# A change to a kernel

A Trainium2 kernel in Tile for eight cores. Each change is traced through the code before it is run; then its result is given, and at the end why.

## The inputs

From the reference program:

~~~python
kernel_name = 'mk_adj_preln_d1_adj_r2_6c73da'
_drawn_inputs = setup_float32
def setup_float32(seed: int=0):
    np.random.seed(seed)
    _w = jnp.asarray
    def _rec_inputs():
        import jax
        import jax.numpy as jnp
        _gk = jax.random.key(0)
        x = -0.0005207 + 1.001 * jax.random.normal(jax.random.fold_in(_gk, 1), (16, 512, 128), jnp.float32)
        _a = jax.random.bernoulli(jax.random.fold_in(_gk, 2), 0.03125, (16, 512, 512))
        _a = jnp.logical_or(_a, jnp.swapaxes(_a, -1, -2))
        _a = jnp.logical_or(_a, jnp.eye(512, dtype=bool))
        _af = _a.astype(jnp.float32)
        _af = _af * jax.random.uniform(jax.random.fold_in(_gk, 3), (16, 512, 512), jnp.float32, 0.05, 1)
        adj = _af
        return (x, adj)
    x, adj = _rec_inputs()
    def _L0_gnn_setup():
        import jax, jax.numpy as jnp
        import numpy as np
        B, N, F = (8, 512, 128)
        OUT, REL = (128, 16)
        NADJ = 7
        key = jax.random.key(0)
        k0, k1, k2, k3, k4 = jax.random.split(key, 5)
        features = jax.random.normal(k0, (B, N, F), dtype=jnp.float32)
        A1 = jax.random.uniform(k1, (B, N, N), dtype=jnp.float32)
        A2 = jax.random.uniform(k2, (B, N, N), dtype=jnp.float32)
        W = jax.random.normal(k3, (NADJ, F + REL, OUT), dtype=jnp.float32) * 0.05
        W_edges = jnp.ones((NADJ, REL), dtype=jnp.float32)
        b = jax.random.uniform(k4, (N, OUT), dtype=jnp.float32, minval=-0.05, maxval=0.05)
        return {'features': features, 'A1': A1, 'A2': A2, 'W': W, 'W_edges': W_edges, 'b': b}
    _L0_gnn_all = _L0_gnn_setup()
    _L0_gnn_in = {k: v for k, v in _L0_gnn_all.items() if k in ('W', 'W_edges', 'b')}
    del _L0_gnn_all
    return {'x': x, 'adj': adj, 'L0_gnn_W': _L0_gnn_in['W'], 'L0_gnn_W_edges': _L0_gnn_in['W_edges'], 'L0_gnn_b': _L0_gnn_in['b']}
def setup_float32(seed=0):
    import zlib
    import numpy as np
    out = dict(_drawn_inputs(seed))
    spreads = {'L0_gnn_W_edges': (1.0, 0.2)}
    factors = {'L0_gnn_b': 8.0}
    for name, (base, spread) in spreads.items():
        noise = np.random.default_rng([zlib.crc32(name.encode()), seed]).standard_normal(out[name].shape)
        drawn = base * np.exp(spread * noise) if base else spread * noise
        out[name] = jnp.asarray(drawn.astype(out[name].dtype))
    for name, factor in factors.items():
        out[name] = (out[name] * factor).astype(out[name].dtype)
    return out
def setup_inputs():
    return {k: jnp.asarray(v).astype(jnp.bfloat16) for k, v in setup_float32(0).items()}
~~~

## The kernel

This version passes the check below.

~~~python
import concourse.bass as bass
from concourse import mybir
from concourse.libnrt import (
    PhysicalAddress,
    get_dma_mask_from_physical,
    logical_to_physical_core_id,
)
F32 = mybir.dt.float32
BF = mybir.dt.bfloat16
ACT = mybir.ActivationFunctionType
ALU = mybir.AluOpType
ENG = mybir.EngineType
AX = mybir.AxisListType
CORES = ("core_b", "core_a", "hbm")
SLOT = [r & 1 | (r & 4) >> 1 | (r & 2) << 1 for r in range(8)]
ADJ = (0, 1, 3, 4)
EYE = (2, 5, 6)
def input_shard_spec():
    return {"x": (CORES, None, None), "adj": (CORES, None, None)}
def kernel(tc, ins, outs):
    nc = tc.nc
    x, adj, W, We, b = (ins[k] for k in ("x", "adj", "L0_gnn_W", "L0_gnn_W_edges", "L0_gnn_b"))
    out = outs[0]
    NB, N, F, R, T = 2, 512, 128, 7, 4
    from contextlib import ExitStack
    with ExitStack() as st:
        const = st.enter_context(tc.tile_pool(name="const", bufs=1))
        big = st.enter_context(tc.tile_pool(name="big", bufs=1))
        psM = st.enter_context(tc.tile_pool(name="psM", bufs=4, space=bass.MemoryType.PSUM))
        psO = st.enter_context(tc.tile_pool(name="psO", bufs=4, space=bass.MemoryType.PSUM))
        xs = big.tile([128, NB, T, F], BF, name="xs")
        A = [big.tile([128, T, N], BF, name=f"A{i}") for i in range(NB)]
        Wm = const.tile([128, R, 128], BF, name="Wm")
        Wr = const.tile([16, R, 128], BF, name="Wr")
        WeT = const.tile([16, R], BF, name="WeT")
        bs = const.tile([128, T, 128], BF, name="bs")
        warm = const.tile([128, 128], BF, name="warm")
        ident = const.tile([128, 128], BF, name="ident")
        ones = const.tile([128, 1], BF, name="ones")
        eps = const.tile([128, 1], F32, name="eps")
        rs = [const.tile([128, 4, 32], BF, name=f"rs{i}") for i in range(NB)]
        WeB = const.tile([16, 4, 128], BF, name="WeB")
        cz = const.tile([128, 512], BF, name="cz")
        ccol = const.tile([128, 3], F32, name="ccol")
        sts = const.tile([128, NB, T, 6], F32, name="sts")
        mv = const.tile([128, NB, T, 2], F32, name="mv")
        std = const.tile([128, NB, T], F32, name="std")
        rstd = const.tile([128, NB, T], F32, name="rstd")
        nmr = const.tile([128, NB, T], F32, name="nmr")
        xb = big.tile([128, NB, T, F], BF, name="xb")
        h = [big.tile([128, T, F], BF, name=f"h{i}") for i in range(NB)]
        hT = [big.tile([128, N], BF, name=f"hT{i}") for i in range(NB)]
        AT = [big.tile([128, T, T, 128], BF, name=f"AT{i}") for i in range(NB)]
        G1 = [big.tile([128, N], BF, name=f"G1{i}") for i in range(NB)]
        G2 = [big.tile([128, T, 128], BF, name=f"G2{i}") for i in range(NB)]
        rsT = [big.tile([128, 128], BF, name=f"rsT{i}") for i in range(NB)]
        er = [[big.tile([128, N], BF, name=f"er{i}{k}") for k in range(3)] for i in range(NB)]
        em = [[big.tile([128, N], BF, name=f"em{i}{k}") for k in range(2)] for i in range(NB)]
        ae = [big.tile([128, 4, 4, 128], BF, name=f"ae{i}") for i in range(NB)]
        ah = [big.tile([128, 2, 2, 128], BF, name=f"ah{i}") for i in range(NB)]
        hy = [big.tile([128, T, F], BF, name=f"hy{i}") for i in range(NB)]
        PIECES = [(i, q, 2) for i in range(NB) for q in (0, 2)]
        am = [big.tile([128, 2, F], BF, name=f"am{k}") for k in range(4)]
        om = [big.tile([128, 2, F], BF, name=f"om{k}") for k in range(4)]
        gath = [big.tile([128, 8, 2, F], BF, name=f"gath{k}") for k in range(4)]
        mine = [g[:, 0] for g in gath]
        cp = big.tile([128, 3, N], BF, name="cp")
        acc = const.tile([128, NB, 3], F32, name="acc")
        sp = [big.tile([128, 3, N], BF, name=f"sp{i}") for i in range(NB)]
        with tc.manual_schedule(engines={ENG.PE, ENG.DVE, ENG.Activation, ENG.Pool, ENG.SP}), ExitStack() as st2:
            def ld_x(eng, i):
                eng.dma_start(xs[:, i], x[i].rearrange("(p t) f -> p t f", t=T))
            def ld_a(eng, i, q):
                eng.dma_start(A[i][:, 2 * q : 2 * q + 2, :], adj[i].rearrange("(p t) m -> p t m", t=T)[:, 2 * q : 2 * q + 2, :])
            ld_x(nc.sync, 0)
            for t in range(T):
                nc.sync.dma_start(A[0][:, t, :], adj[0].rearrange("(p t) m -> p t m", t=T)[:, t, :])
            ld_x(nc.sync, 1)
            with nc.allow_non_contiguous_dma(reason="tiny"):
                nc.sync.dma_start(WeT[:], We.rearrange("r d -> d r"))
            nc.sync.dma_start(Wr[:], W[:, F : F + 16, :].rearrange("r d o -> d r o"))
            nc.sync.dma_start(Wm[:], W[:, 0:F, :].rearrange("r f o -> f r o"))
            ld_a(nc.sync, 1, 0)
            ld_a(nc.sync, 1, 1)
            nc.sync.dma_start(bs[:], b.rearrange("(p t) o -> p t o", t=T))
            nc.vector.memset(warm[:], 0.0)
            nc.vector.memset(eps[:], 1e-5)
            nc.gpsimd.memset(ident[:], 0.0)
            nc.gpsimd.affine_select(
                out=ident[:], in_=ident[:], compare_op=ALU.not_equal, fill=1.0, base=0,
                pattern=[[-1, 128]], channel_multiplier=1,
            )
            nc.gpsimd.memset(ones[:], 1.0)
            nc.gpsimd.memset(WeB[:], 0.0)
            for i in range(NB):
                nc.gpsimd.memset(rs[i][:], 0.0)
            ow = out.rearrange("(c i) (p t) o -> c i p t o", i=NB, t=T)
            cc = st2.enter_context(
                tc.collective(
                    replica_groups=[list(range(8))], shared_outs=[g[:, 1:] for g in gath], sems=2 * len(PIECES)
                )
            )
            def mtile(shape, dt, name):
                return psM.tile(shape, dt, name=name, tag="m")
            pw = mtile([128, N], F32, "pw")
            for _ in range(6):
                nc.tensor.matmul(
                    pw[:].rearrange("p (a c) -> p a c", a=4), lhsT=warm[:],
                    rhs=warm[:].unsqueeze(1).to_broadcast([128, 4, 128]), start=True, stop=True,
                )
            def bn(i, ts):
                for t in ts:
                    nc.vector.bn_stats(sts[:, i, t, :], xs[:, i, t, :])
            def aggr(i, ts):
                for t in ts:
                    nc.vector.bn_aggr(mv[:, i, t, :], sts[:, i, t, :])
            def sqrt(i, a, c):
                nc.scalar.activation(std[:, i, a:c], mv[:, i, a:c, 1], ACT.Sqrt, bias=eps[:], scale=1.0)
            def recip(i, a, c):
                nc.vector.reciprocal(rstd[:, i, a:c], std[:, i, a:c])
            def shift(i, a, c):
                nc.vector.scalar_tensor_tensor(nmr[:, i, a:c], mv[:, i, a:c, 0], -1.0, rstd[:, i, a:c], op0=ALU.mult, op1=ALU.mult)
            def norm(i, ts):
                for t in ts:
                    nc.scalar.activation(h[i][:, t, :], xs[:, i, t, :], ACT.Relu, bias=nmr[:, i, t : t + 1], scale=rstd[:, i, t : t + 1])
            P, H = {}, {}
            def at_pe(i, q):
                if (i, q) != (1, 0):
                    pt = psO.tile([128, T, 2, 128], BF, name="pt", tag="o")
                else:
                    pt = mtile([128, T, 2, 128], BF, "pt")
                P["at", i, q] = pt
                for t in range(2):
                    for t1 in range(T):
                        nc.tensor.transpose(pt[:, t1, t, :], A[i][:, 2 * q + t, t1::4], ident[:])
            def at_ev(i, q):
                (nc.scalar.copy if (i, q) == (0, 0) else nc.vector.tensor_copy)(AT[i][:, :, 2 * q : 2 * q + 2, :], P["at", i, q][:])
            def rs2_pe(i):
                pr = P["rs", i]
                for t1 in range(T):
                    nc.tensor.matmul(pr[:, 1, t1 : t1 + 1], lhsT=sp[i][:, 2, t1::4], rhs=ones[:], start=True, stop=True)
            def asum(i):
                nc.gpsimd.tensor_tensor(sp[i][:, 0:2], A[i][:, 0:2, :], A[i][:, 2:4, :], op=ALU.add)
                nc.gpsimd.tensor_tensor(sp[i][:, 2], sp[i][:, 0], sp[i][:, 1], op=ALU.add)
            def rs1_dve(i, ts):
                for t in ts:
                    nc.vector.tensor_scalar(cp[:, t], A[i][:, t, :], 1.0, 0.0, op0=ALU.mult, op1=ALU.add, accum_out=acc[:, i, t : t + 1])
            def rs1_pe(i):
                P["rs", i] = pr = psO.tile([128, 2, 4], F32, name="pr", tag="o")
                for t in range(1 + 2 * i, T):
                    for t1 in range(T):
                        nc.tensor.matmul(pr[:, 0, t : t + 1], lhsT=AT[i][:, t1, t, :], rhs=ones[:], start=(t1 == 0), stop=(t1 == T - 1))
            def rs_ev(i):
                a = 1 + 2 * i
                nc.vector.tensor_copy(
                    rs[i][:, :, a:8], P["rs", i][:].rearrange("p d t -> p (d t)")[:, a:8].unsqueeze(1).to_broadcast([128, 4, 8 - a])
                )
            def rst_pe(i):
                P["rt", i] = pq = psO.tile([128, 128], BF, name="pq", tag="o")
                nc.tensor.transpose(pq[:], rs[i][:].rearrange("p g d -> p (g d)"), ident[:])
            def rst_ev(i):
                (nc.vector.tensor_copy, nc.scalar.copy)[i](rsT[i][:], P["rt", i][:])
            def ht_pe(i):
                P["ht", i] = ph = mtile([128, N], BF, "ph")
                for t in (0, 1, 3, 2):
                    nc.tensor.transpose(ph[:, t * 128 : (t + 1) * 128], h[i][:, t, :], ident[:])
            def ht_ev(i):
                nc.scalar.copy(hT[i][:], P["ht", i][:])
            def g2_pe(i, ts=range(T)):
                if 0 in ts:
                    P["g2", i] = mtile([128, N], F32, "pg2")
                pg = P["g2", i]
                for t in ts:
                    nc.tensor.matmul(pg[:], lhsT=h[i][:, t, :], rhs=A[i][:, t, :], start=(t == 0), stop=(t == T - 1))
            def g1_pe(i, a=0, c=T):
                P["g1", i, a] = pg = mtile([128, N], F32, "pg1")
                for t in range(T):
                    nc.tensor.matmul(pg[:, 0 : 128 * (c - a)], lhsT=h[i][:, t, :], rhs=AT[i][:, t, a:c].rearrange("j t p -> j (t p)"), start=(t == 0), stop=(t == T - 1))
            def g2_ev(i):
                nc.scalar.copy(G2[i][:], P["g2", i][:].rearrange("f (p t) -> f t p", t=T))
            def g1_ev(i, a=0, c=T, b=0):
                nc.scalar.copy(G1[i][:, 128 * a : 128 * c], P["g1", i, b][:, 128 * (a - b) : 128 * (c - b)])
            def eye_pe(i, k):
                P["e", i, k] = po = mtile([128, N], F32, "pe")
                nc.tensor.matmul(po[:], lhsT=Wm[:, EYE[k], :], rhs=hT[i][:], start=True, stop=True)
            def eye_ev(i, k):
                nc.scalar.activation(er[i][k][:], P["e", i, k][:], ACT.Identity, bias=ccol[:, k : k + 1], scale=1.0)
            def eye_max(i):
                nc.vector.tensor_tensor(em[i][0][:], er[i][0][:], er[i][1][:], op=ALU.max)
            def eye_last(i):
                nc.vector.tensor_tensor(em[i][1][:], em[i][0][:], er[i][2][:], op=ALU.max)
            def em_pe(i, ts=range(T)):
                if i == 0:
                    pf = psO.tile([128, T, 128], BF, name="pf", tag="o")
                else:
                    pf = mtile([128, T, 128], BF, "pf")
                for t in ts:
                    P["em", i, t // 2] = pf
                    nc.tensor.transpose(pf[:, t, :], em[i][1][:, t * 128 : (t + 1) * 128], ident[:])
            def bias(i):
                def mm(t, po, c, first):
                    nc.tensor.matmul(
                        po.rearrange("p r o -> p (r o)"), lhsT=rsT[i][32 * t : 32 * t + 32, :],
                        rhs=cz[32 * t : 32 * t + 32, 128 * c : 128 * (c + po.shape[1])], start=first, stop=not first,
                    )
                for t in (range(T) if i else (0, 1, 3, 2)):
                    P["o", i, t] = psO.tile([128, 4, 128], F32, name="po", tag="o")
                    H[i, t] = P["o", i, t][:, 0:2], P["o", i, t][:, 2:4]
                    if (i, t) == (0, 0):
                        adj_pe(0, 0)
                if i == 1:
                    P["o", 1, "x"] = px = mtile([128, 2, 128], F32, "px")
                    H[1, 1] = px[:], H[1, 1][1]
                for t in range(T):
                    if (i, t) == (1, 1):
                        mm(1, H[1, 1][1], 2, True)
                    else:
                        mm(t, P["o", i, t][:], 0, (i, t) != (0, 0))
                if i == 1:
                    mm(1, H[1, 1][0], 0, True)
            def adj_pe(i, t, part=(1, 0)):
                first = (i, t) == (0, 0)
                for h in part:
                    lhsT, r = ((G1[i][:, t * 128 : (t + 1) * 128], 0), (G2[i][:, t, :], 3))[h]
                    nc.tensor.matmul(
                        H[i, t][h].rearrange("p r o -> p (r o)"), lhsT=lhsT, rhs=Wm[:, r : r + 2, :].rearrange("f r o -> f (r o)"),
                        start=first and h == 1, stop=(h == 0 or (i, t) == (1, 1)) and not first,
                    )
            def half_ev(i, t):
                nc.scalar.copy(ae[i][:, t, 2:4], H[i, t][1])
            def half_max(i, t):
                nc.vector.tensor_tensor(ah[i][:, t % 2], H[i, t][0], ae[i][:, t, 2:4], op=ALU.max)
            def adj_red(i, t):
                nc.vector.tensor_reduce(am[2 * i + t // 2][:, t % 2, :], P["o", i, t][:].rearrange("p r o -> p o r"), axis=AX.X, op=ALU.max)
            def adj_ev(i, t):
                nc.scalar.copy(ae[i][:, t], P["o", i, t][:])
            def adj_max1(i, t, step):
                if step == 0:
                    nc.vector.tensor_tensor(ah[i][:, t % 2], ae[i][:, t, 0:2, :], ae[i][:, t, 2:4, :], op=ALU.max)
                else:
                    nc.vector.tensor_tensor(am[2 * i + t // 2][:, t % 2, :], ah[i][:, t % 2, 0, :], ah[i][:, t % 2, 1, :], op=ALU.max)
            def fin_max(k, a=0, c=2):
                i, t0, n = PIECES[k]
                nc.vector.tensor_tensor(om[k][:, a:c], P["em", i, t0 // 2][:, t0 + a : t0 + c, :], am[k][:, a:c], op=ALU.max)
            def fin_add(k, a=0, c=2):
                i, t0, n = PIECES[k]
                nc.vector.tensor_tensor(mine[k][:, a:c], om[k][:, a:c], xb[:, i, t0 + a : t0 + c, :], op=ALU.add)
            def hy_norm(i, ts):
                for t in ts:
                    nc.vector.tensor_scalar(hy[i][:, t, :], xs[:, i, t, :], mv[:, i, t, 0:1], rstd[:, i, t : t + 1], op0=ALU.subtract, op1=ALU.mult)
            def hy_relu(i, a, c):
                nc.vector.tensor_scalar(h[i][:, a:c, :], hy[i][:, a:c, :], 0.0, None, op0=ALU.max)
            bn(0, (0, 1))
            aggr(0, (0, 1))
            sqrt(0, 0, 2)
            bn(0, (2, 3))
            recip(0, 0, 2)
            aggr(0, (2, 3))
            sqrt(0, 2, 4)
            hy_norm(0, (0, 1))
            recip(0, 2, 4)
            hy_relu(0, 0, 2)
            shift(0, 2, 4)
            hy_norm(0, (3,))
            norm(0, (2,))
            at_pe(0, 0)
            hy_relu(0, 3, 4)
            at_ev(0, 0)
            at_pe(0, 1)
            at_ev(0, 1)
            for g, r in enumerate(ADJ):
                nc.gpsimd.tensor_copy(WeB[:, g, 4 * (g // 2) :: 33], WeT[:, r : r + 1].to_broadcast([16, 4]))
            asum(0)
            asum(1)
            nc.gpsimd.tensor_tensor(xb[:, 0], xs[:, 0], bs[:], op=ALU.add)
            g2_pe(0, (0, 1))
            pc = psO.tile([128, 3], F32, name="pc", tag="o")
            for k, r in enumerate(EYE):
                nc.tensor.matmul(pc[:, k : k + 1], lhsT=Wr[:, r, :], rhs=WeT[:, r : r + 1], start=True, stop=True)
            pz = psO.tile([128, 512], F32, name="pz", tag="o")
            for g, r in enumerate(ADJ):
                nc.tensor.matmul(pz[:, g * 128 : (g + 1) * 128], lhsT=WeB[:, g, :], rhs=Wr[:, r, :], start=True, stop=True)
            nc.scalar.copy(cz[:], pz[:])
            ht_pe(0)
            ht_ev(0)
            g2_pe(0, (2, 3))
            bn(1, range(T))
            aggr(1, range(T))
            rs1_dve(0, (0,))
            nc.vector.tensor_copy(ccol[:], pc[:])
            sqrt(1, 0, 4)
            g2_ev(0)
            recip(1, 0, 4)
            shift(1, 0, 4)
            g1_pe(0)
            g1_ev(0)
            norm(1, (0, 1, 2))
            rs1_pe(0)
            hy_norm(1, (3,))
            nc.vector.tensor_copy(rs[0][:, :, 0:1], acc[:, 0, 0:1].unsqueeze(1).to_broadcast([128, 4, 1]))
            hy_relu(1, 3, 4)
            rs1_dve(1, (0,))
            at_pe(1, 0)
            at_ev(1, 0)
            at_pe(1, 1)
            rs2_pe(0)
            rs_ev(0)
            at_ev(1, 1)
            eye_pe(0, 0)
            eye_ev(0, 0)
            eye_pe(0, 1)
            eye_ev(0, 1)
            rst_pe(0)
            rst_ev(0)
            rs1_dve(1, (1, 2))
            nc.gpsimd.tensor_copy(rs[1][:, :, 0:3], acc[:, 1].unsqueeze(1).to_broadcast([128, 4, 3]))
            nc.gpsimd.tensor_tensor(xb[:, 1], xs[:, 1], bs[:], op=ALU.add)
            ht_pe(1)
            ht_ev(1)
            eye_pe(0, 2)
            eye_ev(0, 2)
            bias(0)
            adj_pe(0, 1)
            adj_pe(0, 2)
            adj_pe(0, 3)
            eye_max(0)
            adj_red(0, 0)
            eye_pe(1, 0)
            eye_last(0)
            adj_red(0, 1)
            adj_ev(0, 3)
            eye_ev(1, 0)
            for k in (1, 2):
                eye_pe(1, k)
                eye_ev(1, k)
            em_pe(0)
            g2_pe(1, (0,))
            rs1_pe(1)
            rs2_pe(1)
            g2_pe(1, (1,))
            adj_max1(0, 3, 0)
            for t in range(2):
                fin_max(0, t, t + 1)
            adj_max1(0, 3, 1)
            rs_ev(1)
            for t in range(2):
                fin_add(0, t, t + 1)
            adj_red(0, 2)
            g2_pe(1, (2,))
            rst_pe(1)
            g2_pe(1, (3,))
            rst_ev(1)
            g2_ev(1)
            fin_max(1, 1, 2)
            fin_max(1, 0, 1)
            fin_add(1, 1, 2)
            fin_add(1, 0, 1)
            eye_max(1)
            eye_last(1)
            g1_pe(1, 0, 2)
            g1_ev(1, 0, 1)
            g1_ev(1, 1, 2)
            bias(1)
            adj_pe(1, 0)
            adj_pe(1, 1)
            half_ev(1, 1)
            em_pe(1, (0, 1))
            g1_pe(1, 2, 4)
            em_pe(1, (2, 3))
            g1_ev(1, 2, 3, 2)
            g1_ev(1, 3, 4, 2)
            for h in (1, 0):
                for t in (2, 3):
                    adj_pe(1, t, (h,))
            adj_ev(1, 2)
            adj_red(1, 0)
            half_max(1, 1)
            fin_max(2, 0, 1)
            adj_max1(1, 1, 1)
            fin_add(2, 0, 1)
            fin_max(2, 1, 2)
            fin_add(2, 1, 2)
            adj_red(1, 3)
            adj_max1(1, 2, 0)
            fin_max(3, 1, 2)
            adj_max1(1, 2, 1)
            fin_add(3, 1, 2)
            fin_max(3, 0, 1)
            fin_add(3, 0, 1)
            def sends(k, q):
                if k == 2 and SLOT[q] == 1:
                    return [slice(0, 2)]
                return [slice(t, t + 1) for t in ((1, 0) if k == 3 else (0, 1))]
            for arm in tc.SwitchCoreId([ENG.Pool, ENG.SP], n=512):
                rank = arm.logical % 8
                base = arm.logical - rank
                node = arm.node_id_4
                phys = [logical_to_physical_core_id(base + q, node, trn_type="TRN2") for q in range(8)]
                dst = PhysicalAddress.from_phys(phys[0], node_id=node)
                masks = [get_dma_mask_from_physical(p, phys[0]) for p in phys]
                bits = [bin(m).count("1") for m in masks]
                if rank == 0:
                    cc.wait_entry_barrier(synchronizes=[g[:, 1:] for g in gath])
                    order = [(k, a, c) for k in range(4) for a, c in ((0, 1), (1, 4), (4, 8))]
                    order.insert(1, order.pop(3))
                    for k, a, c in order:
                        i, t0, n = PIECES[k]
                        if c > 1:
                            cc.wait_inc(
                                cc.sems[2 * k + a // 4], sum(bits[q] * len(sends(k, q)) for q in range(1, 8) if a <= SLOT[q] < c),
                                acquire=[gath[k][:, max(a, 1) : c]],
                            )
                        nc.sync.dma_start(
                            ow[a:c, i, :, t0 : t0 + n].rearrange("c p t o -> p c t o"), gath[k][:, a:c],
                        )
                else:
                    for k, (i, t0, n) in enumerate(PIECES):
                        for t in sends(k, rank):
                            cc.remote_dma(
                                gath[k][:, SLOT[rank], t], mine[k][:, t], remote_sem=cc.sems[2 * k + SLOT[rank] // 4],
                                pid=dst.pnc, routing_id=dst.rid, dma_engine_mask=masks[rank],
                            )
~~~

## The check

Each version is built for the chip and then run in the instruction-level simulator with its race detector on. The run must end, and the outputs must be finite and agree with the reference within bounds. A version can fail by a data race, a semaphore race, a deadlock, NaN or inf, wrong values, a read of memory that it has not written, or a refusal by the build. The simulator fills memory that was never written with NaN and refuses most reads of bytes that still belong to an earlier tile. Tile gives a tile its slot at its first write; tiles of one tag take their slots in the order in which the code first writes them, while other ready work may be reordered; a deadlock over slots is found when the kernel is built. The race detector takes semaphore waits and drains, with what follows from them, as order. Queue order serves between TensorE's matmuls and transposes, except in the row-tile case below; on another engine it does not order a compute instruction's write after an earlier compute instruction's read, whatever the distance. It also counts as data races, when nothing orders them, two engines on one PSUM bank and 32-partition quadrant, reads included; two matmuls from different row tiles of one tiling mode into one bank and quadrant; and two Pool instructions in which different Q7 cores both read or both write the same 16 partitions, the cores being counted from each operand's start partition. A wait on an engine's compute instruction covers its earlier compute instructions. Most reads of SBUF or PSUM bytes last written under another tensor's name are refused, padding included.

## Change 1, to the kernel above

~~~diff
--- before.py
+++ after.py
@@ -138,10 +138,15 @@
             def rs2_pe(i):
                 pr = P["rs", i]
                 for t1 in range(T):
-                    nc.tensor.matmul(pr[:, 1, t1 : t1 + 1], lhsT=sp[i][:, 2, t1::4], rhs=ones[:], start=True, stop=True)
+                    parts = (0, 1) if i else (2,)
+                    for k in parts:
+                        nc.tensor.matmul(
+                            pr[:, 1, t1 : t1 + 1], lhsT=sp[i][:, k, t1::4], rhs=ones[:], start=k == parts[0], stop=k == parts[-1],
+                        )
             def asum(i):
                 nc.gpsimd.tensor_tensor(sp[i][:, 0:2], A[i][:, 0:2, :], A[i][:, 2:4, :], op=ALU.add)
-                nc.gpsimd.tensor_tensor(sp[i][:, 2], sp[i][:, 0], sp[i][:, 1], op=ALU.add)
+                if i == 0:
+                    nc.gpsimd.tensor_tensor(sp[i][:, 2], sp[i][:, 0], sp[i][:, 1], op=ALU.add)
             def rs1_dve(i, ts):
                 for t in ts:
                     nc.vector.tensor_scalar(cp[:, t], A[i][:, t, :], 1.0, 0.0, op0=ALU.mult, op1=ALU.add, accum_out=acc[:, i, t : t + 1])
@@ -191,11 +196,11 @@
                 nc.vector.tensor_tensor(em[i][1][:], em[i][0][:], er[i][2][:], op=ALU.max)
             def em_pe(i, ts=range(T)):
                 if i == 0:
-                    pf = psO.tile([128, T, 128], BF, name="pf", tag="o")
+                    P["em", i] = psO.tile([128, T, 128], BF, name="pf", tag="o")
                 else:
-                    pf = mtile([128, T, 128], BF, "pf")
-                for t in ts:
-                    P["em", i, t // 2] = pf
+                    P["em", i] = mtile([128, T, 128], BF, "pf")
+                pf = P["em", i]
+                for t in ts:
                     nc.tensor.transpose(pf[:, t, :], em[i][1][:, t * 128 : (t + 1) * 128], ident[:])
             def bias(i):
                 def mm(t, po, c, first):
@@ -203,28 +208,34 @@
                         po.rearrange("p r o -> p (r o)"), lhsT=rsT[i][32 * t : 32 * t + 32, :],
                         rhs=cz[32 * t : 32 * t + 32, 128 * c : 128 * (c + po.shape[1])], start=first, stop=not first,
                     )
-                for t in (range(T) if i else (0, 1, 3, 2)):
+                for t in ((0, 1, 3, 2), (0, 2, 1, 3))[i]:
                     P["o", i, t] = psO.tile([128, 4, 128], F32, name="po", tag="o")
                     H[i, t] = P["o", i, t][:, 0:2], P["o", i, t][:, 2:4]
                     if (i, t) == (0, 0):
                         adj_pe(0, 0)
-                if i == 1:
-                    P["o", 1, "x"] = px = mtile([128, 2, 128], F32, "px")
-                    H[1, 1] = px[:], H[1, 1][1]
-                for t in range(T):
-                    if (i, t) == (1, 1):
-                        mm(1, H[1, 1][1], 2, True)
-                    else:
-                        mm(t, P["o", i, t][:], 0, (i, t) != (0, 0))
-                if i == 1:
-                    mm(1, H[1, 1][0], 0, True)
+                if i == 0:
+                    for t in range(T):
+                        mm(t, P["o", i, t][:], 0, t != 0)
+                    return
+                Z, Y = P["o", 1, 0], P["o", 1, 1]
+                for t in range(2):
+                    H[1, t] = Y[:, 2 * t : 2 * t + 2], Z[:, 2 * t : 2 * t + 2]
+                px = mtile([128, 2, 128], F32, "px")
+                H[1, 3] = px[:], H[1, 3][1]
+                mm(0, H[1, 0][1], 2, True)
+                mm(1, H[1, 1][0], 0, True)
+                mm(3, H[1, 3][1], 2, True)
+                mm(2, P["o", 1, 2][:], 0, True)
+                mm(3, H[1, 3][0], 0, True)
+                mm(0, H[1, 0][0], 0, False)
+                mm(1, H[1, 1][1], 2, False)
             def adj_pe(i, t, part=(1, 0)):
                 first = (i, t) == (0, 0)
                 for h in part:
                     lhsT, r = ((G1[i][:, t * 128 : (t + 1) * 128], 0), (G2[i][:, t, :], 3))[h]
                     nc.tensor.matmul(
                         H[i, t][h].rearrange("p r o -> p (r o)"), lhsT=lhsT, rhs=Wm[:, r : r + 2, :].rearrange("f r o -> f (r o)"),
-                        start=first and h == 1, stop=(h == 0 or (i, t) == (1, 1)) and not first,
+                        start=first and h == 1, stop=(h == 0 or i == 1 and t in (1, 3)) and not first and (i, t) != (1, 0),
                     )
             def half_ev(i, t):
                 nc.scalar.copy(ae[i][:, t, 2:4], H[i, t][1])
@@ -241,7 +252,7 @@
                     nc.vector.tensor_tensor(am[2 * i + t // 2][:, t % 2, :], ah[i][:, t % 2, 0, :], ah[i][:, t % 2, 1, :], op=ALU.max)
             def fin_max(k, a=0, c=2):
                 i, t0, n = PIECES[k]
-                nc.vector.tensor_tensor(om[k][:, a:c], P["em", i, t0 // 2][:, t0 + a : t0 + c, :], am[k][:, a:c], op=ALU.max)
+                nc.vector.tensor_tensor(om[k][:, a:c], P["em", i][:, t0 + a : t0 + c, :], am[k][:, a:c], op=ALU.max)
             def fin_add(k, a=0, c=2):
                 i, t0, n = PIECES[k]
                 nc.vector.tensor_tensor(mine[k][:, a:c], om[k][:, a:c], xb[:, i, t0 + a : t0 + c, :], op=ALU.add)
@@ -354,43 +365,47 @@
             fin_max(1, 1, 2)
             fin_max(1, 0, 1)
             fin_add(1, 1, 2)
+            eye_max(1)
             fin_add(1, 0, 1)
-            eye_max(1)
             eye_last(1)
             g1_pe(1, 0, 2)
             g1_ev(1, 0, 1)
             g1_ev(1, 1, 2)
             bias(1)
-            adj_pe(1, 0)
-            adj_pe(1, 1)
+            for half in (1, 0):
+                for t in (0, 1):
+                    adj_pe(1, t, (half,))
             half_ev(1, 1)
-            em_pe(1, (0, 1))
+            half_ev(1, 0)
             g1_pe(1, 2, 4)
-            em_pe(1, (2, 3))
+            em_pe(1)
             g1_ev(1, 2, 3, 2)
             g1_ev(1, 3, 4, 2)
-            for h in (1, 0):
-                for t in (2, 3):
-                    adj_pe(1, t, (h,))
+            adj_pe(1, 3, (1,))
+            adj_pe(1, 2)
+            adj_pe(1, 3, (0,))
+            half_ev(1, 3)
             adj_ev(1, 2)
-            adj_red(1, 0)
             half_max(1, 1)
+            half_max(1, 0)
+            adj_max1(1, 1, 1)
+            adj_max1(1, 0, 1)
+            fin_max(2, 1, 2)
             fin_max(2, 0, 1)
-            adj_max1(1, 1, 1)
+            fin_add(2, 1, 2)
             fin_add(2, 0, 1)
-            fin_max(2, 1, 2)
-            fin_add(2, 1, 2)
-            adj_red(1, 3)
+            half_max(1, 3)
             adj_max1(1, 2, 0)
+            adj_max1(1, 3, 1)
+            adj_max1(1, 2, 1)
             fin_max(3, 1, 2)
-            adj_max1(1, 2, 1)
+            fin_max(3, 0, 1)
             fin_add(3, 1, 2)
-            fin_max(3, 0, 1)
             fin_add(3, 0, 1)
             def sends(k, q):
                 if k == 2 and SLOT[q] == 1:
                     return [slice(0, 2)]
-                return [slice(t, t + 1) for t in ((1, 0) if k == 3 else (0, 1))]
+                return [slice(t, t + 1) for t in ((1, 0) if k else (0, 1))]
             for arm in tc.SwitchCoreId([ENG.Pool, ENG.SP], n=512):
                 rank = arm.logical % 8
                 base = arm.logical - rank
@@ -402,7 +417,7 @@
                 if rank == 0:
                     cc.wait_entry_barrier(synchronizes=[g[:, 1:] for g in gath])
                     order = [(k, a, c) for k in range(4) for a, c in ((0, 1), (1, 4), (4, 8))]
-                    order.insert(1, order.pop(3))
+                    order.insert(2, order.pop(3))
                     for k, a, c in order:
                         i, t0, n = PIECES[k]
                         if c > 1:
~~~

### Trace

1. Hunks in order.
 - `rs2_pe`: for i=1, two matmuls per column of `pr` (psO tag "o") read `sp[1]` planes 0 and 1. `asum(1)` no longer writes plane 2.
 - `em_pe`: `P["em", i]` replaces the per-pair key; image 1 uses one `pf` (tag "m").
 - `bias`: image 1 gets a new layout. Z is `P["o",1,0]`, Y is `P["o",1,1]`, `px` (tag "m") now serves t=3, and the matmul order is new.
 - `adj_pe`: stop flags only.
 - `fin_max`: key only.
 - Schedule: the image 1 tail on PE, ACT and DVE is reordered, with half_ev/half_max for t=0, 1, 3.
 - `sends` and `order`: send order for k=1, 2, and the position of store (1,0,1).

2. Does anything still read plane 2 of `sp[1]`? `parts = (0, 1) if i else (2,)` reads plane 2 only for i=0, and asum(0) writes it. Planes 0 and 1 of `sp[1]` are written by asum's first add. For t1=0, k=0 starts column 0 and k=1 accumulates; t1=3 runs the same way. Each start clears the written-bits of the bank, but every earlier column is finished by then, and the Trainium skill's PSUM page says the data stay. Column 3 of `pr[:,0]` was completed by `rs1_pe(1)`. The sum is A0+A2+A1+A3, as before. Closed.

3. Is every `P["em", i]` read from the right tile? There is one call per image, covering all four t. `fin_max` reads `P["em", i][:, t0+a : t0+c]`; for k=3, a=1 that is t=3, written by the fourth transpose. Closed.

4. Slots of tag "o". The tiles first written before bias(1) end with po02, po03, pf0, pr1, pq1. Their last readers are adj_red(0,2), adj_ev(0,3), fin_max(1,0,1), rs_ev(1) and rst_ev(1), all issued before bias(1) on ACT or DVE, and none needs a later PE instruction. First writes are then Z, Y, P["o",1,3], P["o",1,2]. On tag "m", px, pg1(1,2) and pf follow pg1(1,0); the older holders pe10 to pe12 and pg2 were evacuated by ACT. PE's `adj_pe(1,2)` half 0 waits for `g1_ev(1,2,3,2)`, which follows `half_ev(1,0)`; that needs `adj_pe(1,0,(1,))` and `adj_pe(1,1,(1,))`, both earlier on PE. No cycle.

5. Values in bias(1). `H[1, t] = Y[:, 2 * t : 2 * t + 2], Z[:, 2 * t : 2 * t + 2]`: H[1,0] is Y[0:2], Z[0:2] and H[1,1] is Y[2:4], Z[2:4].
 - `mm(0, H[1, 0][1], 2, True)`: starts bank Z, columns 0-255, from cz columns 256-511.
 - `mm(1, H[1, 1][0], 0, True)`: starts bank Y, columns 256-511, from cz 0-255.
 - `mm(3, ...[1], 2, True)`: po3 upper half. `mm(2, ..., 0, True)`: all of po2. `mm(3, H[1,3][0], 0, True)`: px.
 - `mm(0, H[1, 0][0], 0, False)`: Y[0:2], bits clear, so it overwrites. `mm(1, H[1, 1][1], 2, False)`: Z[2:4], likewise.
 Each later adj_pe adds once to its half. The numbers are right if the writes land in order. On the chip the stop flags do not change the sums: the PSUM page says `last_mm` has no effect.

6. Which row tiles write which bank? `lhsT=rsT[i][32 * t : 32 * t + 32, :]` has 32 partitions starting at 32t, so t selects the row tile. Bank Z is written by mm(0), row tile 0, and by mm(1), row tile 1. Bank Y is written by mm(1), row tile 1, and mm(0), row tile 0. All have M=128, so all four quadrants are shared. In the earlier version each bank took K=32 matmuls from one row tile only: po t from t, and px from t=1, as po1 did.

7. Does something order mm(0→Z) with mm(1→Z)? The issue sequence of row tiles is 0, 1, 3, 2, 3, 0, 1, all in the same 32-row mode. No 128-row matmul stands between; the first adj_pe comes after the last mm. Tile adds no wait here: two TensorE instructions get queue order only, and its P10 entry excepts different row tiles in one bank. The slot waits of Y, po3, po2 and px are on evacuations of older tiles, issued before bias(1), so none of them follows mm(0→Z). The PSUM page says that software must synchronise different row tiles on one bank, and that such writes raise the collision.

8. Could the repeated row tile 3 be the fence? By the TensorE page matmuls start and end in program order, and mm(3→px) is on the rows of mm(3→po3), which likely puts time between the pairs. Yet the check takes semaphore waits and drains as order, and TensorE queue order not between different row tiles of one tiling mode in one bank and quadrant. The link from mm(0→Z) to mm(3→po3) crosses row tiles, as does mm(3→px) to mm(1→Z). Same-tile links give only mm(0→Z) before mm(0→Y) and mm(1→Y) before mm(1→Z). The pairs in Z and in Y therefore stay unordered under that rule. A detector that credits the separator would let this by; that is the remaining doubt.

9. Readers of the shared banks. `half_ev(1,1)` and `half_ev(1,0)` (ACT) read Z after both half-1 adj_pe, and no PE write to Z follows. half_max (DVE) reads Y after both half-0 matmuls, with `ae` as its SBUF operand: one PSUM input. Z is ACT's only and Y is DVE's only. `half_ev(1,3)` reads po3 and `half_max(1,3)` reads px: separate banks. Closed.

10. DVE tail. `half_max(1,3)` overwrites `ah[1][:,1]` after `adj_max1(1,1,1)` read it, and `adj_max1(1,2,0)` overwrites `ah[1][:,0]` after `adj_max1(1,0,1)`; Tile tracks both. Every am slice precedes its fin_max: am[3][1] from adj_max1(1,3,1), am[3][0] from adj_max1(1,2,1). Closed.

11. Sends. Reversing t for k=1, 2 leaves the number of sends per rank unchanged, so the wait totals match; SLOT 1 with k=2 still sends once. `order.insert(2, order.pop(3))` keeps 12 entries, each with its own wait. Closed.

12. Weighing: reordering, slots and sends hold. What stands is banks Z and Y, each written by row tiles 0 and 1 of one mode with no wait between. It is present on every schedule, so a reported data race, a PSUM bank conflict, is the forecast.

Verdict before the run: it fails with a data race (chance of passing: 27 in 100).

### Result

The version failed with a data race.

~~~text
concourse.bass_interp.WorkerRaceCondition: Worker process crashed during simulation: 1 (exit code 1), 2 (exit code 1), 3 (exit code 1), 4 (exit code 1), 5 (exit code 1), 6 (exit code 1), 7 (exit code 1), 8 (exit code 1)
Worker 1 raised bass_rust.PsumBankConflict: PSUM bank conflict (core 0): PE WRITE(po_441) and the earlier PE WRITE(po_441) both use PSUM bank 4, partitions 0-31, and nothing orders them: the earlier instruction is PE instruction #246 and engine PE is only synchronized with PE instructions through #232. PSUM collision: two Tensor Engine matmuls from different row tiles (stationary operands at SBUF partitions 32 and 0, tiling mode 32x128) write the same PSUM bank quadrant (partitions 0-127 and 0-127) without ordering. The PE array runs different row tiles of one tiling mode concurrently; on trn2 [cut]
Prior Instruction I-445 :  PE Matmult out=[dt.float32@po_441_set+256:[[512, 128], [1, 256]]] in=[dt.bfloat16@cz_120_set+16384:[[512, 32], [1, 256]], dt.bfloat16@rsT1_139_set+4096:[[128, 32], [1, 128]]] start_tensor_calc=True stop_tensor_calc=False tile_size=(32, 128) tile_position=(32, 0) ldweights=False  layer=timed_kernel
Current Instruction I-449 :  PE Matmult out=[dt.float32@po_441_set:[[512, 128], [1, 256]]] in=[dt.bfloat16@cz_120_set:[[512, 32], [1, 256]], dt.bfloat16@rsT1_139_set:[[128, 32], [1, 128]]] start_tensor_calc=False stop_tensor_calc=True tile_size=(32, 128) tile_position=(0, 0) ldweights=False  layer=timed_kernel
Prior Instruction Traceback:
File "kernel.py", line 374, in kernel
bias(1)
File "kernel.py", line 226, in bias
mm(1, H[1, 1][0], 0, True)
File "kernel.py", line 207, in mm
nc.tensor.matmul(
~~~

## Trying a fix

Steps 6 and 7 name this fault. The message shows it on bank 4, `po_441`: I-445, stationary at partition 32, is `mm(1, H[1, 1][0], 0, True)`; I-449, at partition 0, is `mm(0, H[1, 0][0], 0, False)`. The mirrored pair in Z needs the same cure.

~~~diff
--- before.py
+++ after.py
@@ -42,4 +42,5 @@
         WeB = const.tile([16, 4, 128], BF, name="WeB")
         cz = const.tile([128, 512], BF, name="cz")
+        cy = const.tile([128, 2, 2, 256], BF, name="cy")
         ccol = const.tile([128, 3], F32, name="ccol")
         sts = const.tile([128, NB, T, 6], F32, name="sts")
@@ -93,4 +94,5 @@
             nc.gpsimd.memset(ones[:], 1.0)
             nc.gpsimd.memset(WeB[:], 0.0)
+            nc.gpsimd.memset(cy[:], 0.0)
             for i in range(NB):
                 nc.gpsimd.memset(rs[i][:], 0.0)
@@ -223,11 +225,12 @@
                 px = mtile([128, 2, 128], F32, "px")
                 H[1, 3] = px[:], H[1, 3][1]
-                mm(0, H[1, 0][1], 2, True)
-                mm(1, H[1, 1][0], 0, True)
+                for half, bank in ((1, Z), (0, Y)):
+                    nc.tensor.matmul(
+                        bank[:].rearrange("p r o -> p (r o)"), lhsT=rsT[1][:],
+                        rhs=cy[:, half].rearrange("p t c -> p (t c)"), start=True, stop=False,
+                    )
                 mm(3, H[1, 3][1], 2, True)
                 mm(2, P["o", 1, 2][:], 0, True)
                 mm(3, H[1, 3][0], 0, True)
-                mm(0, H[1, 0][0], 0, False)
-                mm(1, H[1, 1][1], 2, False)
             def adj_pe(i, t, part=(1, 0)):
                 first = (i, t) == (0, 0)
@@ -300,4 +303,8 @@
             rs1_dve(0, (0,))
             nc.vector.tensor_copy(ccol[:], pc[:])
+            for t in range(2):
+                nc.vector.tensor_copy(
+                    cy[32 * t : 32 * t + 32, :, t, :], cz[32 * t : 32 * t + 32, :].rearrange("p (h c) -> p h c", h=2)
+                )
             sqrt(1, 0, 4)
             g2_ev(0)
~~~

One 128-row matmul now fills each of Z and Y, so neither bank sees a 32-row tile. In `cy`, t=0 keeps only rows 0-31 and t=1 only rows 32-63; all other rows are zero, so each half gets its old bias. The new tile takes 2 KiB per partition. Its memset and two copies bring tracked dependencies, and first-write order stays Z, Y, po3, po2. The remaining risk is a later fault that the first report hid. Chance of passing: 87 in 100.

The patched version passed the check.

The pass confirms the repair as a whole: with `cy` the values agree with the reference, and no second fault showed. No run tested the memset, the copies or either bank alone, and the patched version was not run on a chip. The patch cures the fault in Y and Z, adding no wait between row tiles. It gives up the four 32-row matmuls there and adds a tile, a Pool memset and two DVE copies.

## Why change 1 failed

The rule, in the check and on the Trainium skill's PSUM page, is that software must order different row tiles of one tiling mode on one bank and quadrant. Before the change each bank of image 1 took its 32-row matmuls from one row tile, so queue order was enough. The skill measured a collision error for such unordered writes, so the hazard is real on a chip; whether these separated matmuls would actually overlap was not run.

The trace in hindsight. The forecast was right. Steps 6 and 7 decided it. Step 8's doubt is settled: the intervening row tile 3 pair is not credited as order.

Step 11 is false in "each with its own wait": `if c > 1:` gives no `cc.wait_inc` to the four entries with c = 1, the moved (1, 0, 1) among them. Those entries store only core 0's own piece, so the conclusion there is unaffected.

When matmuls with 32-partition stationary operands are rearranged to share PSUM tiles, list the row tile and bank of each; two row tiles of one tiling mode in one bank and quadrant need an order between them that the check counts, such as a wait, or one matmul over all the rows in their place, and matmuls of other 32-row tiles issued in between do not serve.
